# Last-layer token mixer: projection matmuls interleaved with the inverse transform, and reordered hand-over to the next sub-block

A Trainium2 kernel in raw Bass, reviewed for correctness before it was run.

## The reference

~~~python
import numpy as np
import jax
import jax.numpy as jnp
def _softmax(x, axis=-1):
    return jax.nn.softmax(x, axis=axis)
def _gelu(x):
    return jax.nn.gelu(x, approximate=True)
def _silu(x):
    return jax.nn.silu(x)
def _sigmoid(x):
    return jax.nn.sigmoid(x)
def _layernorm(x, axis=-1, eps=1e-05):
    m = jnp.mean(x, axis=axis, keepdims=True)
    v = jnp.var(x, axis=axis, keepdims=True)
    return (x - m) / jnp.sqrt(v + eps)
def _scatter_add(tgt, idx, src, axis=0):
    return tgt.at[idx].add(src)
def _segment_sum(src, seg, n):
    return jax.ops.segment_sum(src, seg, n)
kernel_name = 'mk_vit_tower_postln_d1_tok_img256_r4_9f76ac'
def setup_inputs(seed: int=0):
    np.random.seed(seed)
    _w = jnp.asarray
    def _rec_inputs():
        import jax
        import jax.numpy as jnp
        _rk = jax.random.key(seed)
        x = -0.000928989 + 1.00043 * jax.random.normal(jax.random.fold_in(_rk, 1), (64, 64, 64, 1), jnp.float32)
        return x
    x = _rec_inputs()
    def _L0_tok_setup():
        import jax, jax.numpy as jnp
        import numpy as np
        B, S, D_A, D_V, D_U, L, M1, M2 = (16, 64, 3, 32, 1, 4, 12, 12)
        MID = 4 * D_U
        def conv1x1(x, w, b):
            return jnp.einsum('bixy,oi->boxy', x, w) + b[None, :, None, None]
        def fourier_layer(x, fw_i):
            Bm, C, M, N = x.shape
            x_ft = jnp.fft.rfft2(x, s=(M, N), norm='ortho')
            w_lo = fw_i[0, ..., 0] + 1j * fw_i[0, ..., 1]
            w_hi = fw_i[1, ..., 0] + 1j * fw_i[1, ..., 1]
            lo = jnp.einsum('bixy,ioxy->boxy', x_ft[:, :, :M1, :M2], w_lo)
            hi = jnp.einsum('bixy,ioxy->boxy', x_ft[:, :, -M1:, :M2], w_hi)
            out_ft = jnp.zeros(x_ft.shape, dtype=x_ft.dtype)
            out_ft = out_ft.at[:, :, :M1, :M2].set(lo)
            out_ft = out_ft.at[:, :, -M1:, :M2].set(hi)
            return jnp.fft.irfft2(out_ft, s=(M, N), norm='ortho')
        def make_grid(b, sx, sy):
            gx = jnp.broadcast_to(jnp.linspace(0.0, 1.0, sx)[None, :, None], (b, sx, sy))
            gy = jnp.broadcast_to(jnp.linspace(0.0, 1.0, sy)[None, None, :], (b, sx, sy))
            return jnp.stack([gx, gy], axis=-1)
        key = jax.random.key(seed)
        ks = jax.random.split(key, 12)
        sc_v = 1.0 / np.sqrt(D_V)
        inp = {'x': jax.random.normal(ks[0], (B, S, S, D_A - 2), dtype=jnp.float32), 'p_w': jax.random.normal(ks[1], (D_V, D_A), dtype=jnp.float32) / np.sqrt(D_A), 'p_b': jnp.zeros((D_V,), dtype=jnp.float32), 'fw': jax.random.normal(ks[2], (L, 2, D_V, D_V, M1, M2, 2), dtype=jnp.float32) * sc_v, 'w1_w': jax.random.normal(ks[3], (L, D_V, D_V), dtype=jnp.float32) * sc_v, 'w1_b': jnp.zeros((L, D_V), dtype=jnp.float32), 'w2_w': jax.random.normal(ks[4], (L, D_V, D_V), dtype=jnp.float32) * sc_v, 'w2_b': jnp.zeros((L, D_V), dtype=jnp.float32), 'q1_w': jax.random.normal(ks[5], (MID, D_V), dtype=jnp.float32) * sc_v, 'q1_b': jnp.zeros((MID,), dtype=jnp.float32), 'q2_w': jax.random.normal(ks[6], (D_U, MID), dtype=jnp.float32) / np.sqrt(MID), 'q2_b': jnp.zeros((D_U,), dtype=jnp.float32)}
        return inp
    _L0_tok_all = _L0_tok_setup()
    _L0_tok_in = {k: v for k, v in _L0_tok_all.items() if k in ('p_w', 'p_b', 'fw', 'w1_w', 'w1_b', 'w2_w', 'w2_b', 'q1_w', 'q1_b', 'q2_w', 'q2_b')}
    del _L0_tok_all
    def _L0_attn_setup():
        import jax, jax.numpy as jnp
        import numpy as np
        U_DECAY = 0.97
        X_DECAY = 0.97
        LN_EPS = 1e-05
        L1_EPS = 1e-12
        def _ln(x):
            m = jnp.mean(x, axis=-1, keepdims=True)
            v = jnp.mean((x - m) ** 2, axis=-1, keepdims=True)
            return (x - m) * jax.lax.rsqrt(v + LN_EPS)
        key = jax.random.key(seed)
        k0, k1, k2, k3 = jax.random.split(key, 4)
        B, T, d, n = (8, 64, 64, 256)
        embeddings = jax.random.normal(k0, (B, T, d), dtype=jnp.float32)
        E = jax.random.normal(k1, (d, n), dtype=jnp.float32) / n ** 0.5
        Dx = jax.random.normal(k2, (n, d), dtype=jnp.float32) / d ** 0.5
        Dy = jax.random.normal(k3, (n, d), dtype=jnp.float32) / d ** 0.5
        return {'embeddings': embeddings, 'E': E, 'Dx': Dx, 'Dy': Dy}
    _L0_attn_all = _L0_attn_setup()
    _L0_attn_in = {k: v for k, v in _L0_attn_all.items() if k in ('E', 'Dx', 'Dy')}
    del _L0_attn_all
    def _L0_ffn_setup():
        import jax, jax.numpy as jnp
        import numpy as np
        DIM = 64
        HEADS = 8
        NUM_KEYS = 64
        NUM_KV = NUM_KEYS ** 2
        PK_TOPK = 16
        FINAL_TOPK = 16
        DIM_KEY = DIM // 2
        P = 2
        def _pk(x, Wq_pk, pk_keys):
            b, n, _ = x.shape
            q = (x @ Wq_pk).reshape(b, n, P, HEADS, DIM_KEY).transpose(2, 0, 1, 3, 4)
            sim = jnp.einsum('pbnhd,pkhd->pbnhk', q, pk_keys)
            scores, idx = jax.lax.top_k(sim, PK_TOPK)
            idx0 = idx[0]
            idx1 = idx[1] * NUM_KEYS
            index = (idx0[..., :, None] + idx1[..., None, :]).reshape(b, n, HEADS, PK_TOPK * PK_TOPK)
            score = (scores[0][..., :, None] + scores[1][..., None, :]).reshape(b, n, HEADS, PK_TOPK * PK_TOPK)
            final_scores, pk_idx = jax.lax.top_k(score, FINAL_TOPK)
            final_indices = jnp.take_along_axis(index, pk_idx, axis=-1)
            final_scores = jax.nn.softmax(final_scores, axis=-1)
            return (final_scores, final_indices)
        key = jax.random.key(seed)
        ks = jax.random.split(key, 7)
        b, n = (2, 256)
        std = 0.02
        x = jax.random.normal(ks[0], (b, n, DIM), dtype=jnp.float32)
        Wq_pk = jax.random.normal(ks[1], (DIM, P * HEADS * DIM_KEY), dtype=jnp.float32) * std
        pk_keys = jax.random.normal(ks[2], (P, NUM_KEYS, HEADS, DIM_KEY), dtype=jnp.float32) * std
        Wq = jax.random.normal(ks[3], (DIM, HEADS * DIM), dtype=jnp.float32) * std
        keys_table = jax.random.normal(ks[4], (NUM_KV * HEADS, DIM), dtype=jnp.float32) * std
        values_table = jax.random.normal(ks[5], (NUM_KV * HEADS, DIM), dtype=jnp.float32) * std
        Wo = jax.random.normal(ks[6], (DIM * HEADS, DIM), dtype=jnp.float32) * std
        return {'x': x, 'Wq_pk': Wq_pk, 'pk_keys': pk_keys, 'Wq': Wq, 'keys_table': keys_table, 'values_table': values_table, 'Wo': Wo}
    _L0_ffn_all = _L0_ffn_setup()
    _L0_ffn_in = {k: v for k, v in _L0_ffn_all.items() if k in ('Wq_pk', 'pk_keys', 'Wq', 'keys_table', 'values_table', 'Wo')}
    del _L0_ffn_all
    return {'x': x, 'L0_tok_p_w': _L0_tok_in['p_w'], 'L0_tok_p_b': _L0_tok_in['p_b'], 'L0_tok_fw': _L0_tok_in['fw'], 'L0_tok_w1_w': _L0_tok_in['w1_w'], 'L0_tok_w1_b': _L0_tok_in['w1_b'], 'L0_tok_w2_w': _L0_tok_in['w2_w'], 'L0_tok_w2_b': _L0_tok_in['w2_b'], 'L0_tok_q1_w': _L0_tok_in['q1_w'], 'L0_tok_q1_b': _L0_tok_in['q1_b'], 'L0_tok_q2_w': _L0_tok_in['q2_w'], 'L0_tok_q2_b': _L0_tok_in['q2_b'], 'L0_attn_E': _L0_attn_in['E'], 'L0_attn_Dx': _L0_attn_in['Dx'], 'L0_attn_Dy': _L0_attn_in['Dy'], 'L0_ffn_Wq_pk': _L0_ffn_in['Wq_pk'], 'L0_ffn_pk_keys': _L0_ffn_in['pk_keys'], 'L0_ffn_Wq': _L0_ffn_in['Wq'], 'L0_ffn_keys_table': _L0_ffn_in['keys_table'], 'L0_ffn_values_table': _L0_ffn_in['values_table'], 'L0_ffn_Wo': _L0_ffn_in['Wo']}
def reference(x, L0_tok_p_w, L0_tok_p_b, L0_tok_fw, L0_tok_w1_w, L0_tok_w1_b, L0_tok_w2_w, L0_tok_w2_b, L0_tok_q1_w, L0_tok_q1_b, L0_tok_q2_w, L0_tok_q2_b, L0_attn_E, L0_attn_Dx, L0_attn_Dy, L0_ffn_Wq_pk, L0_ffn_pk_keys, L0_ffn_Wq, L0_ffn_keys_table, L0_ffn_values_table, L0_ffn_Wo):
    import jax
    import jax.numpy as jnp
    def _L0_tok_ref(x, p_w, p_b, fw, w1_w, w1_b, w2_w, w2_b, q1_w, q1_b, q2_w, q2_b):
        import jax, jax.numpy as jnp
        import numpy as np
        B, S, D_A, D_V, D_U, L, M1, M2 = (16, 64, 3, 32, 1, 4, 12, 12)
        MID = 4 * D_U
        def conv1x1(x, w, b):
            return jnp.einsum('bixy,oi->boxy', x, w) + b[None, :, None, None]
        def fourier_layer(x, fw_i):
            Bm, C, M, N = x.shape
            x_ft = jnp.fft.rfft2(x, s=(M, N), norm='ortho')
            w_lo = fw_i[0, ..., 0] + 1j * fw_i[0, ..., 1]
            w_hi = fw_i[1, ..., 0] + 1j * fw_i[1, ..., 1]
            lo = jnp.einsum('bixy,ioxy->boxy', x_ft[:, :, :M1, :M2], w_lo)
            hi = jnp.einsum('bixy,ioxy->boxy', x_ft[:, :, -M1:, :M2], w_hi)
            out_ft = jnp.zeros(x_ft.shape, dtype=x_ft.dtype)
            out_ft = out_ft.at[:, :, :M1, :M2].set(lo)
            out_ft = out_ft.at[:, :, -M1:, :M2].set(hi)
            return jnp.fft.irfft2(out_ft, s=(M, N), norm='ortho')
        def make_grid(b, sx, sy):
            gx = jnp.broadcast_to(jnp.linspace(0.0, 1.0, sx)[None, :, None], (b, sx, sy))
            gy = jnp.broadcast_to(jnp.linspace(0.0, 1.0, sy)[None, None, :], (b, sx, sy))
            return jnp.stack([gx, gy], axis=-1)
        b, sx, sy = (x.shape[0], x.shape[1], x.shape[2])
        grid = make_grid(b, sx, sy)
        h = jnp.concatenate([x, grid], axis=-1)
        h = jnp.transpose(h, (0, 3, 1, 2))
        h = conv1x1(h, p_w, p_b)
        for i in range(L):
            x1 = fourier_layer(h, fw[i])
            x1 = jax.nn.relu(conv1x1(x1, w1_w[i], w1_b[i]))
            x1 = conv1x1(x1, w2_w[i], w2_b[i])
            h = h + x1
        h = conv1x1(h, q1_w, q1_b)
        h = jax.nn.relu(h)
        h = conv1x1(h, q2_w, q2_b)
        return jnp.squeeze(h)
    def _L0_attn_ref(embeddings, E, Dx, Dy):
        import jax, jax.numpy as jnp
        import numpy as np
        U_DECAY = 0.97
        X_DECAY = 0.97
        LN_EPS = 1e-05
        L1_EPS = 1e-12
        def _ln(x):
            m = jnp.mean(x, axis=-1, keepdims=True)
            v = jnp.mean((x - m) ** 2, axis=-1, keepdims=True)
            return (x - m) * jax.lax.rsqrt(v + LN_EPS)
        B, T, d = embeddings.shape
        n = E.shape[1]
        def step(carry, v_prev):
            x_state, rho = carry
            x_update = jax.nn.relu(v_prev @ Dx.T)
            x_t = X_DECAY * x_state + x_update
            x_t = x_t / jnp.maximum(jnp.sum(jnp.abs(x_t), axis=-1, keepdims=True), L1_EPS)
            a_star = jnp.einsum('bdn,bn->bd', rho, x_t)
            y_core = _ln(a_star) @ Dy.T
            y_t = jax.nn.relu(y_core) * jax.nn.relu(x_t)
            v_star = _ln(y_t @ E.T)
            rho_t = U_DECAY * rho + _ln(v_prev)[:, :, None] * x_t[:, None, :]
            return ((x_t, rho_t), v_star)
        x0 = jnp.zeros((B, n), dtype=embeddings.dtype)
        rho0 = jnp.zeros((B, d, n), dtype=embeddings.dtype)
        _, vs = jax.lax.scan(step, (x0, rho0), jnp.swapaxes(embeddings, 0, 1))
        return jnp.swapaxes(vs, 0, 1)
    def _L0_ffn_ref(x, Wq_pk, pk_keys, Wq, keys_table, values_table, Wo):
        import jax, jax.numpy as jnp
        import numpy as np
        DIM = 64
        HEADS = 8
        NUM_KEYS = 64
        NUM_KV = NUM_KEYS ** 2
        PK_TOPK = 16
        FINAL_TOPK = 16
        DIM_KEY = DIM // 2
        P = 2
        def _pk(x, Wq_pk, pk_keys):
            b, n, _ = x.shape
            q = (x @ Wq_pk).reshape(b, n, P, HEADS, DIM_KEY).transpose(2, 0, 1, 3, 4)
            sim = jnp.einsum('pbnhd,pkhd->pbnhk', q, pk_keys)
            scores, idx = jax.lax.top_k(sim, PK_TOPK)
            idx0 = idx[0]
            idx1 = idx[1] * NUM_KEYS
            index = (idx0[..., :, None] + idx1[..., None, :]).reshape(b, n, HEADS, PK_TOPK * PK_TOPK)
            score = (scores[0][..., :, None] + scores[1][..., None, :]).reshape(b, n, HEADS, PK_TOPK * PK_TOPK)
            final_scores, pk_idx = jax.lax.top_k(score, FINAL_TOPK)
            final_indices = jnp.take_along_axis(index, pk_idx, axis=-1)
            final_scores = jax.nn.softmax(final_scores, axis=-1)
            return (final_scores, final_indices)
        b, n, d = x.shape
        q = (x @ Wq).reshape(b, n, HEADS, DIM) * DIM ** (-0.5)
        kv_scores, indices = _pk(x, Wq_pk, pk_keys)
        offsets = jnp.arange(HEADS, dtype=indices.dtype) * NUM_KV
        ind = indices + offsets[None, None, :, None]
        k = jnp.einsum('bnhk,bnhkd->bnhd', kv_scores, keys_table[ind])
        v = jnp.einsum('bnhk,bnhkd->bnhd', kv_scores, values_table[ind])
        sim = jnp.einsum('bihd,bjhd->bhij', q, k)
        neg = -jnp.finfo(sim.dtype).max
        causal = jnp.tril(jnp.ones((n, n), dtype=bool))
        sim = jnp.where(causal, sim, neg)
        attn = jax.nn.softmax(sim, axis=-1)
        out = jnp.einsum('bhij,bjhd->bhid', attn, v)
        out = out.transpose(0, 2, 1, 3).reshape(b, n, HEADS * DIM)
        return out @ Wo
    h = _L0_tok_ref(x, L0_tok_p_w, L0_tok_p_b, L0_tok_fw, L0_tok_w1_w, L0_tok_w1_b, L0_tok_w2_w, L0_tok_w2_b, L0_tok_q1_w, L0_tok_q1_b, L0_tok_q2_w, L0_tok_q2_b)
    h = _layernorm(h + _L0_attn_ref(h, L0_attn_E, L0_attn_Dx, L0_attn_Dy), axis=-1)
    h = _layernorm(h + _L0_ffn_ref(h, L0_ffn_Wq_pk, L0_ffn_pk_keys, L0_ffn_Wq, L0_ffn_keys_table, L0_ffn_values_table, L0_ffn_Wo), axis=-1)
    return h
_drawn_inputs = setup_inputs
def setup_inputs(seed=0):
    import zlib
    import numpy as np
    out = dict(_drawn_inputs(seed))
    spreads = {'L0_tok_p_b': (0.0, 0.1),
     'L0_tok_w1_b': (0.0, 0.1),
     'L0_tok_w2_b': (0.0, 0.1),
     'L0_tok_q1_b': (0.0, 0.1)}
    factors = {'L0_ffn_Wq_pk': 8.0,
     'L0_ffn_pk_keys': 8.0,
     'L0_ffn_Wq': 64.0,
     'L0_ffn_keys_table': 64.0,
     'L0_ffn_values_table': 8.0,
     'L0_ffn_Wo': 8.0}
    for name, (base, spread) in spreads.items():
        noise = np.random.default_rng([zlib.crc32(name.encode()), seed]).standard_normal(out[name].shape)
        drawn = base * np.exp(spread * noise) if base else spread * noise
        out[name] = jnp.asarray(drawn.astype(out[name].dtype))
    for name, factor in factors.items():
        out[name] = (out[name] * factor).astype(out[name].dtype)
    return out
~~~

## The kernel before

This version passed the check below.

Parts that the change does not touch are left out, as marked.

~~~python
import numpy as np
import concourse.bass as bass
from concourse import mybir
from contextlib import ExitStack
F32 = mybir.dt.float32
U32 = mybir.dt.uint32
ALU = mybir.AluOpType
ACT = mybir.ActivationFunctionType
AX = mybir.AxisListType
B, S, C, L, MODES, MID = 64, 64, 32, 4, 12, 4
K1, K2 = 2 * MODES, MODES
NB = 16
CH = B // NB
BP = B // 2
TC = NB // 2
NM = MODES * K2
D = 64
N = 256
H, NK, TOPK, DK = 8, 64, 16, 32
DECAY = 0.97
NEG = -3.0e38
CAND = [(0, 1, 16), (1, 2, 8), (2, 3, 5), (3, 4, 4), (4, 5, 3), (5, 8, 2), (8, 16, 1)]
NC = sum((b - a) * n for a, b, n in CAND)
FILLS = [(m, x, min(3, 16 - x) if x < 12 else 2) for m in range(2) for x in (0, 3, 6, 9, 12, 14)]
def host_constants():
# ... lines 26 to 57 left out
    gridc = np.concatenate([np.tile(grid, 2)[:, None], np.tile(grid[None, :], (128, 1))], 1)
    out = dict(inv_x=inv_x, inv_y=inv_y, fwd_y=fwd_y, fwd_x=fwd_x, fwd_x0=fwd_x0, sign=sign, pmask=pmask,
               e_const=e.reshape(16, NB * NM), gridc=gridc)
    return {k: np.ascontiguousarray(v.astype(np.float32)) for k, v in out.items()}
def _dft(img, kx, ky):
    pos = np.arange(S)
    return np.exp(-2j * np.pi * np.outer(kx, pos) / S) @ img @ np.exp(-2j * np.pi * np.outer(pos, ky) / S) / S
def host_layout(x, L0_tok_p_w, L0_tok_p_b, L0_tok_fw, L0_tok_w1_w, L0_tok_w1_b, L0_tok_w2_w, L0_tok_w2_b,
                L0_tok_q1_w, L0_tok_q1_b, L0_tok_q2_w, L0_tok_q2_b):
# ... lines 67 to 79 left out
    a["w2rep"] = np.tile(L0_tok_w2_w, (1, 1, 4))
# ... lines 81 to 85 left out
    a["b2col"] = bias.reshape(L, 128, 3)[:, :, 2:3]
    pw = np.concatenate([L0_tok_p_w, L0_tok_p_b[:, None]], 1)
    p0 = np.zeros((4, 4, 4, C), np.float32)
    for q in range(4):
        p0[q, :, q] = pw.T
    a["p0"] = p0.reshape(16, 128)
    a["tail"] = np.concatenate([pw, L0_tok_q1_w.T, L0_tok_w2_b.T], 1)
    a["tailb"] = np.tile(np.concatenate([L0_tok_q1_b, L0_tok_q2_w[0], L0_tok_q2_b])[None], (128, 1))
    return {k: np.ascontiguousarray(v) for k, v in a.items()}
def ffn_constants():
    s, t = np.meshgrid(np.arange(S), np.arange(S), indexing="ij")
# ... lines 97 to 99 left out
    rowbase = np.tile((np.repeat(np.arange(H), TOPK) * NK * NK)[None], (128, 1))
    iota = np.tile(np.arange(NC)[None], (128, 1))
    return dict(masks=np.concatenate([np.tile(decay, (2, 1)), causal, rowbase, iota], 1).astype(np.float32))
def ffn_layout(L0_attn_E, L0_attn_Dx, L0_attn_Dy, L0_ffn_Wq_pk, L0_ffn_pk_keys, L0_ffn_Wq, L0_ffn_keys_table,
               L0_ffn_values_table, L0_ffn_Wo):
    a = dict(
        dxt=np.tile(L0_attn_Dx.T, (2, 1)), dyt=L0_attn_Dy.T,
# ... lines 107 to 110 left out
        kvtab=np.concatenate([L0_ffn_keys_table, L0_ffn_values_table], 1))
    return {k: np.ascontiguousarray(v) for k, v in a.items()}
ARENA = 53100
def vision_tower(nc, T, out):
    ctx = ExitStack()
    with ctx:
        arena = ctx.enter_context(nc.sbuf_tensor("arena", [128, ARENA], F32))
        bank = [ctx.enter_context(nc.psum_tensor(f"bank{i}", [128, 512], F32)) for i in range(8)]
        TB, RB, PB, FB = bank[0:2], bank[2:4], bank[4], bank[5:8]
        YB = TB[1:2] + RB
        gd = nc.dram_tensor("modes_mixed", (128, MODES, 4 * 96), F32, kind="Internal").ap()
        fr = nc.dram_tensor("modes_relu", (2, 96, 16, 96), F32, kind="Internal").ap()
        fx = nc.dram_tensor("modes_x", (2 * K1, B * K2), F32, kind="Internal").ap()
        used = [0]
        def sb(cols, rows=128):
            used[0] += cols
            assert used[0] <= ARENA, used[0]
            return arena[0:rows, used[0] - cols:used[0]]
        Wt = sb(NM * 2 * C)
        St = sb(NB * NM)
        Dt = sb(16 * 192, 96)
        TG = sb(2048)
        Tt = TG[0:96]
        Gc = TG[:, 0:768]
        Ft = sb(16 * 96, 96)
        Pt = sb(TC * S * MID)
        scratch = sb(4096 + 4096 + 1536)
        Rt = scratch[:, 0:4096]
        Yt = scratch[:, 4096:8192]
        Qt = scratch[:, 8192:9728]
# ... lines 141 to 145 left out
        Pj = hTc
        invx, invy, fwdy, fwdx = sb(128, 96), sb(256, 96), sb(48), sb(192)
        sign, pmask, gridc, ones = sb(2), sb(16), sb(65), sb(128)
        ipw = sb(144)
        ident, pw = ipw[:, 0:128], ipw[:, 128:144]
        w1t, w2t, w2r, dcb, b2c = sb(256), sb(128), sb(128, 32), sb(2), sb(1)
        p0, tail, tailb = sb(128, 16), sb(12, 32), sb(9)
        prod, cf, t4, base = sb(16, 32), sb(16), sb(4), sb(256)
        b2sum = sb(1, 32)
        X = scratch[:, 0:2048]
# ... lines 156 to 170 left out
        KV = sb(4 * 2048)
# ... lines 172 to 182 left out
        fwdx0 = scratch[0:64, 8448:8448 + 96]
        names = """const xload wld fxp fxq fxf fxs fxst swp swe cff prodd cfd base_d eload xcl s0f s0e s_rdy pinit
            w_in wa_in wb_in wfix w1fix dcfix pwf pw_e mixf g_e w1f gp_e gst drdy i1 t_e i2 r_e pf p_e xf x_e qf q_e ff f_e fst
            frt upf upd_e h_d xu_p xu_e cs_p cn th_p th_e rec cd gr_p gr_e a_p ln_in ln_out lt_p lt_e lnv_d la_d yc_p yc_e v_p h1ok
            fr_h fr_t fr_hT fr_s fr_se fr_q fr_qe b2f fch fdif fexp idx wch bch kt_p kt_e sm_p bdif bexp aw at_p at_e av_p av_e
            ot_p ot_e wo_p res_d lch rvv rst done out0 out1 id one passed""".split()
        s = {n: ctx.enter_context(nc.semaphore(n)) for n in names}
        slot = [ctx.enter_context(nc.semaphore(f"slot{i}")) for i in range(4)]
        CREDIT = ("i1", "f_e", "fst", "p_e", "res_d", "out0", "out1")
        NCONST = 22
# ... lines 193 to 195 left out
        def schedule(eng, p):
# ... lines 197 to 199 left out
            def chunk(c, more):
                with eng.Fori(0, L - 1) as l:
                    i, lam, mu = TC * c + 2 * l, L * c + L + l, (L - 1) * c + (L - 1) + l
                    space(lam, mu, (0,), l, c + 1)
                    weigh(i + 1, 1)
                    back(i, 0, i + 2)
                    front(i + 2, 0, 2 * l + 2, c + 1)
                    space(lam, mu, (1, 2, 3), l, c + 1)
                    weigh(i + 2, 0)
                    back(i + 1, 1, i + 3)
                    front(i + 3, 1, 2 * l + 3, c + 1)
                    update(lam, mu)
                    spectrum(lam + 1)
                i, lam = TC * c + TC - 2, L * c + 2 * L - 1
# ... lines 214 to 221 left out
                if more:
                    begin(c + 2)
                    spectrum(L * c + 2 * L, 0, 4)
                back(i + 1, 1, i + 3, True)
                if more:
                    front(i + 3, 1, 1, c + 2)
# ... lines 228 to 243 left out
            with eng.Fori(0, CH - 2) as c:
                chunk(c, True)
            chunk(CH - 2, False)
            i = BP - TC
            with eng.Fori(0, TC // 2 - 1) as n:
# ... lines 249 to 260 left out
        def _(sp):
# ... lines 262 to 264 left out
            for dst, n in ((fwdy, "fwd_y"), (fwdx[:, 0:96], 0), (fwdx[:, 96:192], 1), (sign, "sign"), (pmask, "pmask"),
                           (gridc, "gridc"), (p0, "p0"), (tail, "tail"), (tailb, "tailb"), (invx, "inv_x"), (invy, "inv_y"),
                           (masks[:, 0:320 + NC], "masks"), (dxt, "dxt"), (dyt, "dyt"), (et, "et"), (wqpk, "wqpk"), (pkk, "pkk"),
                           (wq, "wq"), (wo, "wo")):
# ... lines 269 to 277 left out
            def begin(c):
                if isinstance(c, int) and c == 0:
                    weights(0)
                    sp.wait_ge(s["fxs"], 2)
# ... lines 282 to 308 left out
            def modes_back(g):
                for q in range(2):
                    for ri in range(2):
                        for hf in range(2):
                            r0, d0 = ((q * 2 + ri) * 2 + hf) * MODES, hf * 64 + ri * 32 + q * 16
                            sp.dma_start(FRt[d0:d0 + 16, g * 1152:g * 1152 + 1152].rearrange("p (k c) -> p k c", k=MODES),
                                         fr[g, r0:r0 + MODES, :, :].rearrange("k o c -> o k c")).then_inc(s["frt"], 16)
            def space(lam, mu, subs, l, c):
                g = len(subs) // 2
                modes_in(lam, g)
                if mu is None or g == 0:
                    return
                weights(l + 1)
                sp.dma_start(w2t, one("w2bd", l)).then_inc(s["wb_in"], 16)
                sp.dma_start(b2c, one("b2col", l)).then_inc(s["wb_in"], 16)
                for g in range(2):
                    held(sp, "f_e", 4 * (2 * mu + g) + 4 + 1)
                    sp.dma_start(fr[g].rearrange("p o c -> p (o c)"), Ft).then_inc(s["fst"], 16)
                    if g == 0:
                        held(sp, "x_e", 12 * (4 * mu + 3) + 12)
                    held(sp, "fst", 16 * (2 * mu + g + 1) + 1)
                    modes_back(g)
            def back(i, k, fronts, edge=False):
                held(sp, "done", i + 1)
                sp.dma_start(out[bass.ds(i, 1)].rearrange("a p d -> (a p) d"), yt[:, k * 64:k * 64 + 64]).then_inc(s[f"out{k}"], 16)
# ... lines 334 to 337 left out
        def _(pe):
# ... lines 339 to 344 left out
            def start():
                pe.wait_ge(s["const"], 16 * NCONST)
                for f in range(2):
                    for k in range(8):
                        r = (f * 8 + k) * 64
                        last = mm(FB[f][0:64, k * 64:k * 64 + 64], wqpk[:, r:r + 64], pkk[:, r:r + 64], start=True, stop=True)
                    last.then_inc(s["swp"], 1)
                pe.wait_ge(s["xload"], 16)
                for f in range(4):
                    for k in range(8):
                        u = f * 8 + k
                        last = mm(bank[f][0:64, k * 48:k * 48 + 48], x_all[:, u * 64:u * 64 + 64], fwdy, start=True, stop=True)
                    last.then_inc(s["fxp"], 1)
                pe.wait_ge(s["prodd"], 1)
                mm(PB[:, 0:16], ones[0:32, :], prod, start=True, stop=True).then_inc(s["cff"], 1)
                xv = xq.rearrange("p (u r y) -> p u r y", r=2, y=K2)
                pe.wait_ge(s["fxq"], 4)
# ... lines 362 to 369 left out
            def begin(c):
                if isinstance(c, int) and c == 0:
                    start()
                pe.wait_ge(s["eload"], 80 * c + 80)
                for n in range(6):
                    if n >= 2:
                        pe.wait_ge(s["s0e"], 6 * c + n - 1)
                    mm(TB[n % 2][:, 0:384], p0, Et[:, n * 384:n * 384 + 384], start=True, stop=True).then_inc(s["s0f"], 1)
            def spectrum(lam, f0=0, f1=7):
                if f0 == 0:
                    pe.wait_ge(s["wa_in"], 48 * lam + 48)
                    held(pe, "p_e", 4 * lam + 1)
                    mm(PB[:, 0:4], w2r, tail[:, 4:8], start=True, stop=True).then_inc(s["pwf"], 1)
                    pe.wait_ge(s["s_rdy"], lam + 1)
                    held(pe, "wfix", lam + 1)
                for f in range(f0, f1):
                    if f < 6:
                        if f >= 2:
                            held(pe, "g_e", 6 * lam + f - 1)
                        for k in range(24):
                            for hf in range(2):
                                p = slice(64 * hf, 64 * hf + 64)
                                last = mm(TB[f % 2][p, k * 16:k * 16 + 16], Wv[p, f * 24 + k, :], Sv[p, :, 2 * f + k // K2, :, k % K2],
                                          start=True, stop=True)
                        last.then_inc(s["mixf"], 1)
                    if f >= 1:
                        pe.wait_ge(s["g_e"], 6 * lam + f)
                        if f == 1:
                            pe.wait_ge(s["w1fix"], lam + 1)
                        for v in range(2):
                            if f >= 2:
                                pe.wait_ge(s["gp_e"], 24 * lam + 4 * (f - 2) + 2 * v + 2)
                            mm(RB[v][:, 0:384], w1t[:, v * 128:v * 128 + 128], Gc[:, ((f - 1) % 2) * 384:((f - 1) % 2) * 384 + 384],
                               start=True, stop=True).then_inc(s["w1f"], 1)
            def x_back(lam, sub):
                u = 4 * lam + sub
                if sub % 2 == 0:
                    pe.wait_ge(s["drdy"], 128 * (2 * lam + sub // 2) + 128)
                for q in range(4):
                    if q >= 2:
                        pe.wait_ge(s["t_e"], 4 * u + q - 1)
                    for k in range(4):
                        last = mm(TB[q % 2][0:96, k * 128:k * 128 + 128], Dv[:, q * 4 + k, sub % 2, :], invx, start=True, stop=True)
                    last.then_inc(s["i1"], 1)
            def space(lam, mu, subs, l, c):
                x_back(lam, subs[0])
                for sub in subs:
                    u = 4 * lam + sub
                    pe.wait_ge(s["t_e"], 4 * u + 4)
                    w = None if mu is None else 4 * mu + sub
                    for f in range(8):
                        if f == 1 and mu is not None:
                            pe.wait_ge(s["f_e"], 2 * w + 1)
                        if f >= 3:
                            pe.wait_ge(s["r_e"], 8 * u + f - 2)
                        for k in range(2):
                            xq_ = 2 * f + k
                            last = mm(YB[f % 3][:, k * 256:k * 256 + 256], Tt[:, xq_ * 128:xq_ * 128 + 128], invy, start=True, stop=True)
                        last.then_inc(s["i2"], 1)
                    pe.wait_ge(s["p_e"], u + 1)
                    pe.wait_ge(s["pw_e"], lam + 1)
                    if sub == 0:
                        pe.wait_ge(s["pinit"], c + 1)
                    if mu is None:
                        mm(PB[:, :], ident, Pt[:, sub * 512:sub * 512 + 512], start=True, stop=False, skip_group_check=True)
                        pe.wait_ge(s["r_e"], 8 * u + 8)
                        for k in range(32):
                            m, x_ = k // 16, k % 16
                            last = mm(PB[:, k * 16:k * 16 + 16], Rt[:, x_ * 256 + m * 128:x_ * 256 + m * 128 + 128], pw,
                                      start=False, stop=k == 31, skip_group_check=True)
                        last.then_inc(s["pf"], 1)
                        if sub != subs[-1]:
                            x_back(lam, sub + 1)
                        continue
                    for f, (m, x0, n) in enumerate(FILLS):
                        if f < 3:
                            pe.wait_ge(s["r_e"], 8 * u + 6 + f)
                        else:
                            pe.wait_ge(s["x_e"], 12 * w + f - 2)
                        for k in range(n):
                            o = (x0 + k) * 256 + m * 128
                            last = mm(YB[(8 + f) % 3][:, k * 144:k * 144 + 144], Rt[:, o:o + 128], ipw, start=True, stop=True)
                        last.then_inc(s["xf"], 1)
                    for f in range(4):
                        m = f // 2
                        if f < 3:
                            pe.wait_ge(s["x_e"], 12 * w + (6, 11, 12)[f])
                        if f >= 2:
                            pe.wait_ge(s["q_e"], 4 * w + f - 1)
                        for k in range(8):
                            last = mm(TB[f % 2][:, k * 48:k * 48 + 48], Yv[:, m, :, (f % 2) * 8 + k], fwdy, start=True, stop=True)
                        last.then_inc(s["qf"], 1)
                    mm(PB[:, :], ident, Pt[:, sub * 512:sub * 512 + 512], start=True, stop=False)
                    mm(PB[:, :], ident, Pj, start=False, stop=True).then_inc(s["pf"], 1)
                    pe.wait_ge(s["q_e"], 4 * w + 4)
                    if sub != subs[-1]:
                        x_back(lam, sub + 1)
                    for m in range(2):
                        for r in range(2):
                            last = mm(RB[m][0:96, 0:384], fwdx[:, r * 96:r * 96 + 96], Qv[:, m, r], start=(r == 0), stop=(r == 1))
                        last.then_inc(s["ff"], 1)
            def update(lam, mu):
                pe.wait_ge(s["wb_in"], 32 * mu + 32)
                pe.wait_ge(s["f_e"], 2 * (4 * mu + 4) + 1)
                for n in range(6):
                    if n % 3 == 0:
                        pe.wait_ge(s["frt"], 256 * mu + 128 * (n // 3) + 128)
                    if n >= 2:
                        pe.wait_ge(s["upd_e"], 6 * mu + n - 1)
                    cols = slice(n * 384, n * 384 + 384)
                    mm(RB[n % 2][:, 0:384], ident, St[:, cols], start=True, stop=False)
                    mm(RB[n % 2][:, 0:384], w2t, FRt[:, cols], start=False, stop=True).then_inc(s["upf"], 1)
            def recur(c, tile):
                held(pe, "h_d", c + 1)
                B4 = TB + RB
                for f in range(4):
                    nh, b2 = f % 2, f // 2
                    mm(B4[f][:, :], dxt[64 * b2:64 * b2 + 64, nh * 128:nh * 128 + 128], hTc[64 * b2:64 * b2 + 64, :],
                       start=True, stop=True).then_inc(s["xu_p"], 1)
                held(pe, "h_d", c + 1)
                for u in range(TC):
                    for b2 in range(2):
                        p = slice(64 * b2, 64 * b2 + 64)
                        last = mm(PB[p, u * 64:u * 64 + 64], hTc[p, u * 64:u * 64 + 64], ident[p, 64 * b2:64 * b2 + 64], start=True, stop=True)
                last.then_inc(s["th_p"], 1)
                pe.wait_ge(s["one"], 1)
# ... lines 496 to 509 left out
                for u in range(TC):
                    for b2 in range(2):
                        p = slice(64 * b2, 64 * b2 + 64)
                        last = mm(RB[1][p, u * 64:u * 64 + 64], gm[p, u * 64:u * 64 + 64], lnv[p, u * 64:u * 64 + 64], start=True, stop=True)
                last.then_inc(s["a_p"], 1)
                held(pe, "la_d", c + 1)
                for f in range(2):
                    for k in range(4):
                        o = (4 * f + k) * 64
                        last = tr(TB[f][0:64, k * 128:k * 128 + 128], la[:, o:o + 64], ident)
                    last.then_inc(s["lt_p"], 1)
                pe.wait_ge(s["lt_e"], 2 * c + 2)
                for f in range(4):
                    nh, b2 = f % 2, f // 2
                    mm((RB + [PB] + TB)[f][:, :], dyt[:, nh * 128:nh * 128 + 128], laT[:, b2 * 512:b2 * 512 + 512], start=True, stop=True)\
                        .then_inc(s["yc_p"], 1)
                pe.wait_ge(s["yc_e"], 4 * c + 4)
# ... lines 527 to 533 left out
            def front(i, k, tile, chunks):
                held(pe, "fr_h", i + 1)
                tr(FB[0][0:64, 0:128], hs[:, k * 64:k * 64 + 64], ident).then_inc(s["fr_t"], 1)
                pe.wait_ge(s["fr_hT"], i + 1)
                if not isinstance(i, int) or i > 0:
                    pe.wait_ge(s["res_d"], i)
                for n in range(2):
                    last = mm(FB[1 + n][:, :], hsT, simw[:, n * 512:n * 512 + 512], start=True, stop=True)
                last.then_inc(s["fr_s"], 1)
                for n in range(4):
                    last = mm(FB[0][:, n * 128:n * 128 + 128], wq[:, n * 128:n * 128 + 128], hsT, start=True, stop=True)
                last.then_inc(s["fr_q"], 1)
            def back(i, k, fronts, edge=False):
                kvs = KVe if edge else KVs
                held(pe, "fr_qe", fronts)
                held(pe, "bch", BCH * i + 2 * H)
                for n in range(4):
                    last = tr(FB[0][:, n * 128:n * 128 + 128], kvs[:, n * 128:n * 128 + 128], ident)
                last.then_inc(s["kt_p"], 1)
                held(pe, "kt_e", i + 1)
                for h in range(H):
                    r, m = 64 * (h % 2), h // 2
                    last = mm(FB[1 + h % 2][:, m * 128:m * 128 + 128], qT[r:r + 64, k * 512 + m * 128:k * 512 + m * 128 + 128],
                              kT[r:r + 64, m * 128:m * 128 + 128], start=True, stop=True)
                last.then_inc(s["sm_p"], 1)
                held(pe, "aw", i + 1)
                for h in range(H):
                    last = tr(FB[1 + h // 4][:, (h % 4) * 128:(h % 4) * 128 + 128], sc[:, h * 128:h * 128 + 128], ident)
                last.then_inc(s["at_p"], 1)
                pe.wait_ge(s["at_e"], i + 1)
                for h in range(H):
                    a = 4 * (h % 2) + h // 2
                    last = mm(FB[0][:, h * 64:h * 64 + 64], at[:, a * 128:a * 128 + 128], kvs[:, 512 + h * 64:512 + h * 64 + 64],
                              start=True, stop=True)
                last.then_inc(s["av_p"], 1)
                pe.wait_ge(s["av_e"], i + 1)
                for n in range(4):
                    last = tr(FB[1][:, n * 128:n * 128 + 128], ao[:, n * 128:n * 128 + 128], ident)
                last.then_inc(s["ot_p"], 1)
                pe.wait_ge(s["ot_e"], i + 1)
# ... lines 574 to 578 left out
        def _(act):
            A_ = nc.scalar.activation
            def cp(o, i, f=ACT.Copy, **kw):
                return A_(o, i, f, **kw)
            Wn = Wt.rearrange("p (m r o) -> p m r o", m=NM, r=2)
            Gpv = Gp.rearrange("p (k u v y b) -> p k u v y b", k=MODES, u=4, v=2, y=K2)
            Tv = Tt.rearrange("p (x j s) -> p s j x", x=S, j=2)
            Fv = Ft.rearrange("p (o b y) -> p o b y", o=16, b=8)
            def begin(c):
                if isinstance(c, int) and c == 0:
                    for f in range(2):
                        act.wait_ge(s["swp"], f + 1)
# ... lines 591 to 595 left out
                        act.wait_ge(s["fxf"], f + 1)
                        cp(xm[:, f * 384:f * 384 + 384], TB[f][0:48, 0:384]).then_inc(s["fxs"], 1)
                for n in range(6):
                    act.wait_ge(s["s0f"], 6 * c + n + 1)
                    cp(St[:, n * 384:n * 384 + 384], TB[n % 2][:, 0:384]).then_inc(s["s0e" if n < 5 else "s_rdy"], 1)
                act.sem_inc(s["s0e"], 1)
            def spectrum(lam, f0=0, f1=7):
                if f0 == 0:
                    act.wait_ge(s["wa_in"], 48 * lam + 48)
                    cp(w1t[:, 128:256], w1t[:, 128:256], scale=sign[:, 1:2]).then_inc(s["w1fix"], 1)
                    cp(dcb[:, 0:1], dcb[:, 0:1], scale=float(S))
                    cp(dcb[:, 1:2], dcb[:, 1:2], scale=-float(S)).then_inc(s["dcfix"], 1)
                    act.wait_ge(s["w_in"], 16 * lam + 16)
                    cp(Wn[:, :, 0, :], Wn[:, :, 0, :], scale=sign[:, 0:1]).then_inc(s["wfix"], 1)
                    act.wait_ge(s["pwf"], lam + 1)
                    for x4 in range(4):
                        last = cp(pw[:, x4 * 4:x4 * 4 + 4], PB[:, 0:4], scale=pmask[:, x4 * 4:x4 * 4 + 1])
                    last.then_inc(s["pw_e"], 1)
                for f in range(f0, f1):
                    if f < 6:
                        act.wait_ge(s["mixf"], 6 * lam + f + 1)
                        if f >= 2:
                            act.wait_ge(s["w1f"], 12 * lam + 2 * (f - 2) + 2)
                        cp(Gc[:, (f % 2) * 384:(f % 2) * 384 + 384], TB[f % 2][:, 0:384]).then_inc(s["g_e"], 1)
                    if f >= 1:
                        for v in range(2):
                            act.wait_ge(s["w1f"], 12 * lam + 2 * (f - 1) + v + 1)
                            for kk in range(2):
                                kx = 2 * (f - 1) + kk
                                src = RB[v][:, kk * 192:kk * 192 + 192].rearrange("p (y u b) -> p y u b", y=K2, u=4)
                                dst = Gpv[:, kx, :, v].rearrange("p u y b -> p y u b")
                                if kx == 0:
                                    if v == 0:
                                        act.wait_ge(s["dcfix"], lam + 1)
                                    cp(dst[:, 0], src[:, 0], ACT.Identity, bias=dcb[:, v:v + 1])
                                    dst, src = dst[:, 1:K2], src[:, 1:K2]
                                cp(dst, src).then_inc(s["gp_e"], 1)
            def x_back(lam, sub):
                u = 4 * lam + sub
                for q in range(4):
                    act.wait_ge(s["i1"], 4 * u + q + 2)
                    cp(Tv[:, q * 4:q * 4 + 4], TB[q % 2][0:96, :].rearrange("p (s j x) -> p s j x", s=4, j=2)).then_inc(s["t_e"], 1)
            def space(lam, mu, subs, l, c):
                x_back(lam, subs[0])
                for sub in subs:
                    u = 4 * lam + sub
                    for f in range(8):
                        act.wait_ge(s["i2"], 8 * u + f + 1)
                        cp(Rt[:, f * 512:f * 512 + 512], YB[f % 3][:, :], ACT.Relu).then_inc(s["r_e"], 1)
                    if mu is None:
                        act.wait_ge(s["pf"], u + 1)
                        cp(Pt[:, sub * 512:sub * 512 + 512], PB[:, :]).then_inc(s["p_e"], 1)
                        if sub != subs[-1]:
                            x_back(lam, sub + 1)
                        continue
                    w = 4 * mu + sub
                    for f, (m, x0, n) in enumerate(FILLS):
                        act.wait_ge(s["xf"], 12 * w + f + 1)
                        both = YB[(8 + f) % 3][:, 0:n * 144].rearrange("p (s c) -> p s c", s=n)
                        y0, j0 = m * 2048 + x0 * 128, m * 256 + x0 * 16
                        cp(Yt[:, y0:y0 + n * 128].rearrange("p (s c) -> p s c", s=n), both[:, :, 0:128])
                        cp(Pj[:, j0:j0 + n * 16].rearrange("p (s c) -> p s c", s=n), both[:, :, 128:144]).then_inc(s["x_e"], 1)
                    for f in range(4):
                        act.wait_ge(s["qf"], 4 * w + f + 1)
                        cp(Qt[:, f * 384:f * 384 + 384], TB[f % 2][:, 0:384]).then_inc(s["q_e"], 1)
                    act.wait_ge(s["pf"], u + 1)
                    cp(Pt[:, sub * 512:sub * 512 + 512], PB[:, :]).then_inc(s["p_e"], 1)
                    if sub != subs[-1]:
                        x_back(lam, sub + 1)
                    for m in range(2):
                        act.wait_ge(s["ff"], 2 * w + m + 1)
                        if m == 0 and sub % 2 == 0:
                            act.wait_ge(s["fst"], 16 * (2 * mu + sub // 2) + 1)
                        b = (sub % 2) * 4 + 2 * m
                        cp(Fv[:, :, b:b + 2, :], RB[m][0:96, 0:384].rearrange("p (o b y) -> p o b y", o=16, b=2)).then_inc(s["f_e"], 1)
            def update(lam, mu):
                act.wait_ge(s["wb_in"], 32 * mu + 32)
                cp(b2c, b2c, scale=float(S)).then_inc(s["b2f"], 1)
                for n in range(6):
                    act.wait_ge(s["upf"], 6 * mu + n + 1)
                    cp(St[:, n * 384:n * 384 + 384], RB[n % 2][:, 0:384]).then_inc(s["upd_e"], 1)
                act.wait_ge(s["upd_e"], 6 * mu + 6)
                act.wait_ge(s["b2f"], mu + 1)
                dc = St.rearrange("p (g k b y) -> p g k b y", g=2, k=MODES, b=8)[:, :, 0, :, 0]
                cp(dc, dc, ACT.Identity, bias=b2c).then_inc(s["s_rdy"], 1)
            def recur(c, tile):
                B4 = TB + RB
                for f in range(4):
                    nh, b2 = f % 2, f // 2
                    act.wait_ge(s["xu_p"], 4 * c + f + 1)
                    cp(X[:, nh * 1024 + b2 * 512:nh * 1024 + b2 * 512 + 512], B4[f][:, :], ACT.Relu).then_inc(s["xu_e"], 1)
                act.wait_ge(s["th_p"], c + 1)
                cp(htok, PB[:, :]).then_inc(s["th_e"], 1)
                def root(n):
                    act.wait_ge(s["ln_in"], 4 * c + n)
                    cp(var, var, ACT.Sqrt).then_inc(s["ln_out"], 1)
                root(1)
                root(2)
                for f in range(2):
                    act.wait_ge(s["lt_p"], 2 * c + f + 1)
                    dst = laT.rearrange("p (b u t) -> p u b t", b=2, u=TC)[:, f * 4:f * 4 + 4]
                    cp(dst, TB[f][0:64, :].rearrange("p (u b t) -> p u b t", u=4, b=2)).then_inc(s["lt_e"], 1)
                root(3)
                root(4)
# ... lines 700 to 711 left out
            def weigh(i, k):
                act.wait_ge(s["fdif"], i + 1)
                cp(wt[:, k * 128:k * 128 + 128], Vt, ACT.Exp).then_inc(s["fexp"], 1)
            def back(i, k, fronts, edge=False):
                act.wait_ge(s["kt_p"], i + 1)
                cp(kT, FB[0][:, :]).then_inc(s["kt_e"], 1)
# ... lines 718 to 732 left out
        def _(dve):
            V = nc.vector
            def start():
# ... lines 736 to 744 left out
                dve.wait_ge(s["cff"], 1)
                V.tensor_copy(cf, PB[:, 0:16]).then_inc(s["cfd"], 1)
                dve.wait_ge(s["cfd"], 1)
                V.scalar_tensor_tensor(t4, cf[:, 8:12], gridc[:, 0:1], cf[:, 12:16], ALU.mult, ALU.add).then_inc(s["base_d"], 1)
# ... lines 749 to 755 left out
                dve.wait_ge(s["base_d"], 6)
            P4 = Pt.rearrange("p (n m) -> p n m", m=MID)
            Pb = Pt.rearrange("p (u c) -> p u c", u=TC)
            def begin(c):
                if isinstance(c, int) and c == 0:
                    start()
                else:
# ... lines 763 to 765 left out
                held(dve, "wch", WCH * c + 1)
                V.tensor_tensor(Pb, Pb, base.unsqueeze(1).to_broadcast([128, TC, 256]), ALU.add).then_inc(s["pinit"], 1)
            view = lambda a: a.rearrange("p (u d) -> p u d", d=D)
            wide = lambda a: a.unsqueeze(2).to_broadcast([128, TC, D])
            def recur(c, tile):
# ... lines 771 to 776 left out
                def layer_norm(dst, src):
# ... lines 778 to 785 left out
                    link(V.reciprocal(var, var))
                    return V.tensor_tensor(view(dst), view(dst), wide(var), ALU.mult)
                def meanwhile(h):
                    if tile is not None:
                        head_sum(tile, 1, h, KVe)
                dve.wait_ge(s["p_e"], 4 * L * (c + 1) + 1)
                link(V.scalar_tensor_tensor(P4, P4, 0.0, tailb[:, 4:8].unsqueeze(1).to_broadcast([128, TC * S, MID]), ALU.max, ALU.mult))
                link(V.tensor_reduce(hTc, P4, AX.X, ALU.add))
# ... lines 794 to 830 left out
                for f in range(4):
                    nh, b2 = f % 2, f // 2
                    dve.wait_ge(s["yc_p"], 4 * c + f + 1)
                    xs = X[:, nh * 1024 + b2 * 512:nh * 1024 + b2 * 512 + 512]
                    V.scalar_tensor_tensor(xs, (RB + [PB] + TB)[f][:, :], 0.0, xs, ALU.max, ALU.mult).then_inc(s["yc_e"], 1)
                meanwhile(7)
                dve.wait_ge(s["v_p"], c + 1)
# ... lines 838 to 863 left out
            def front(i, k, tile, chunks):
                front_a(i)
                if isinstance(i, int) and i == 0:
                    front_b(i, k)
            def front_a(i):
# ... lines 869 to 927 left out
            def sums(i, k):
                weights_of(i, k)
                for h in range(4):
                    head_sum(i, k, h, KVe)
            def back(i, k, fronts, edge=False):
                if edge:
                    front_b(i + 1, 1 - k)
                else:
                    weights_of(i, k)
                    for h in range(H):
                        if h == 4 and not (isinstance(i, int) and i == BP - 1):
                            front_b(i + 1, 1 - k)
                        head_sum(i, k, h, KVs)
# ... lines 941 to 973 left out
        def _(pool):
            nc.gpsimd.memset(ident, 0.0).then_inc(s["id"], 1)
            pool.wait_ge(s["id"], 1)
            nc.gpsimd.affine_select(out=ident, in_=ident, compare_op=ALU.not_equal, fill=1.0, base=0,
                                    pattern=[[-1, 128]], channel_multiplier=1).then_inc(s["id"], 1)
            def tile(i, k):
# ... lines 980 to 995 left out
FCHA, FCH, LCH, BCH, WCH = 5, 19, 13, 2 * H, 1
NREC = 168
def kernel(**inputs):
# ... lines 999 to 1002 left out
    arrays = {**host_constants(), **ffn_constants(), **host_layout(**mixer), **ffn_layout(**{k: v for k, v in x.items() if k not in mixer})}
    nc = bacc.Bacc("TRN2", target_bir_lowering=False, num_devices=1)
    T = {k: nc.dram_tensor(f"in_{k}", v.shape, mybir.dt.from_np(v.dtype), kind="ExternalInput").ap() for k, v in arrays.items()}
    out = nc.dram_tensor("out", (BP, 128, D), F32, kind="ExternalOutput").ap()
    vision_tower(nc, T, out)
    r = run_bass_kernel_spmd(nc, [{f"in_{k}": v for k, v in arrays.items()}], core_ids=[0])
    return r.results[0]["out"].reshape(B, S, S)
~~~

## The change

In the last Fourier layer (`mu is None`), the 32 small matmuls that project `Rt` through `pw` into `PB` used to wait until ScalarE had evacuated all eight inverse-transform fills. The change splits them into `project(f)`, run two fills behind the transform, so TensorE does useful work while ScalarE applies the ReLU. The next sub-block's `x_back` is issued before the last two projections on TensorE and before the `pf` wait on ScalarE, so both engines have work across the sub-block boundary. The waits on `p_e`, `pw_e` and `pinit` move ahead of the fills because `PB` is now opened earlier.

~~~diff
--- before.py
+++ after.py
@@ -416,31 +416,38 @@
                 for sub in subs:
                     u = 4 * lam + sub
                     pe.wait_ge(s["t_e"], 4 * u + 4)
                     w = None if mu is None else 4 * mu + sub
+                    def project(f):
+                        pe.wait_ge(s["r_e"], 8 * u + f + 1)
+                        for x_ in (2 * f, 2 * f + 1):
+                            for m in range(2):
+                                o = m * 256 + x_ * 16
+                                last = mm(PB[:, o:o + 16], Rt[:, x_ * 256 + m * 128:x_ * 256 + m * 128 + 128], pw,
+                                          start=False, stop=f == 7 and x_ == 15 and m == 1, skip_group_check=True)
+                        return last
+                    pe.wait_ge(s["p_e"], u + 1)
+                    pe.wait_ge(s["pw_e"], lam + 1)
+                    if sub == 0:
+                        pe.wait_ge(s["pinit"], c + 1)
+                    if mu is None:
+                        mm(PB[:, :], ident, Pt[:, sub * 512:sub * 512 + 512], start=True, stop=False, skip_group_check=True)
                     for f in range(8):
                         if f == 1 and mu is not None:
                             pe.wait_ge(s["f_e"], 2 * w + 1)
                         if f >= 3:
                             pe.wait_ge(s["r_e"], 8 * u + f - 2)
                         for k in range(2):
-                            xq_ = 2 * f + k
-                            last = mm(YB[f % 3][:, k * 256:k * 256 + 256], Tt[:, xq_ * 128:xq_ * 128 + 128], invy, start=True, stop=True)
+                            x_ = 2 * f + k
+                            last = mm(YB[f % 3][:, k * 256:k * 256 + 256], Tt[:, x_ * 128:x_ * 128 + 128], invy, start=True, stop=True)
                         last.then_inc(s["i2"], 1)
-                    pe.wait_ge(s["p_e"], u + 1)
-                    pe.wait_ge(s["pw_e"], lam + 1)
-                    if sub == 0:
-                        pe.wait_ge(s["pinit"], c + 1)
+                        if mu is None and f >= 2:
+                            project(f - 2)
                     if mu is None:
-                        mm(PB[:, :], ident, Pt[:, sub * 512:sub * 512 + 512], start=True, stop=False, skip_group_check=True)
-                        pe.wait_ge(s["r_e"], 8 * u + 8)
-                        for k in range(32):
-                            m, x_ = k // 16, k % 16
-                            last = mm(PB[:, k * 16:k * 16 + 16], Rt[:, x_ * 256 + m * 128:x_ * 256 + m * 128 + 128], pw,
-                                      start=False, stop=k == 31, skip_group_check=True)
-                        last.then_inc(s["pf"], 1)
                         if sub != subs[-1]:
                             x_back(lam, sub + 1)
+                        project(6)
+                        project(7).then_inc(s["pf"], 1)
                         continue
                     for f, (m, x0, n) in enumerate(FILLS):
                         if f < 3:
                             pe.wait_ge(s["r_e"], 8 * u + 6 + f)
@@ -642,12 +649,12 @@
                     for f in range(8):
                         act.wait_ge(s["i2"], 8 * u + f + 1)
                         cp(Rt[:, f * 512:f * 512 + 512], YB[f % 3][:, :], ACT.Relu).then_inc(s["r_e"], 1)
                     if mu is None:
+                        if sub != subs[-1]:
+                            x_back(lam, sub + 1)
                         act.wait_ge(s["pf"], u + 1)
                         cp(Pt[:, sub * 512:sub * 512 + 512], PB[:, :]).then_inc(s["p_e"], 1)
-                        if sub != subs[-1]:
-                            x_back(lam, sub + 1)
                         continue
                     w = 4 * mu + sub
                     for f, (m, x0, n) in enumerate(FILLS):
                         act.wait_ge(s["xf"], 12 * w + f + 1)
~~~

## The check

The check is the build for the chip, then a run in the instruction-level simulator with its race detector on. The run must end, and the outputs must be finite and agree with the reference within bounds. The ways it can end:

A. it passes
B. a data race: two accesses to the same memory (SBUF, PSUM or DRAM) that nothing orders, a PSUM bank conflict among them
C. a semaphore race: a wait that different increments can meet, or an increment or clear that is not ordered with a wait and can change what the wait sees
D. deadlock or hang: instructions wait on each other for ever, whether the build finds the cycle, the simulator stops, or the run times out
E. NaN or inf turns up in an output or on the way
F. wrong values: finite, but they differ from the reference by more than the check allows
G. a read of memory that was never written or still holds another tile's data, or an access out of bounds
H. the build refuses the kernel: no space, an operand or instruction that the hardware rules do not allow, or a check of the builder such as low-precision accumulation
I. the chip stops the program with an error

## The review, before the run

**Bank 1, shared by the fills and `x_back` (least trusted).** `TB = bank[0:2]` and `YB = TB[1:2] + RB`, so `YB[0]` and `TB[1]` are both bank 1. Fill f goes to `YB[f % 3]`, so fills 0, 3 and 6 use bank 1. ScalarE reads each with `cp(Rt[...], YB[f % 3][:, :], ACT.Relu).then_inc(s["r_e"], 1)`.

`r_e` is not in `CREDIT`, so fill 6 of sub-block u has been read only once `r_e` reaches 8u+7.

The old code waited `r_e >= 8*u + 8` before `x_back(lam, sub + 1)`, which freed all three `YB` banks. In the new code the loop ends with fill 7 and `project(5)`, whose wait is `8*u + f + 1` = 8u+6. That covers the reads of fills 0 to 5 only. `x_back` follows at once:

- q=0 writes `TB[0]`, bank 0, which is not a `YB` bank. Its last reader is covered by `t_e >= 4*u + 4`. Safe.
- q=1 writes `TB[1]`, bank 1. The `t_e` wait applies only for `q >= 2`. For an even new sub there is a `drdy` wait, which counts DMA loads; for an odd one, such as 2 to 3, there is no wait.
- q=2 waits for `t_e` of the new sub, which ScalarE raises after all eight ReLU copies. That is one step too late to protect q=1.

So TensorE's q=1 write and ScalarE's read of fill 6 are unordered. `i2` orders fill 6 before its read, but nothing orders the read before the overwrite. `project(6)`, which carries the needed wait of 8u+7, comes after `x_back`.

Timing may hide it: q=0 and `project(5)` take time while ScalarE copies 512 columns. That is not an ordering. The Trainium skill's page "PSUM — Partial Sum Buffer" says the hardware does not arbitrate such accesses and that guarding must be by bank and quadrant. A happens-before detector should report it at the first sub-to-sub step of a last layer.

The `mu is not None` path is safe: its `YB[0]` reuse waits for 8u+7 in the FILLS loop, and `x_back` follows later waits.

**`PB` accumulation.** The identity matmul with `start=True` writes all 512 columns and later projections use `start=False`. Fills and `x_back` touch banks 0 to 3 while `PB` is bank 4, so nothing clears its written-bits in between. The earlier contents (`pwf` result, previous sub) are read before `pw_e` and `p_e`, both waited for first. Safe.

**Projection indices.** Old `k = m*16 + x_` gave column `k*16`; new `o = m*256 + x_*16` is equal. `x_` in (2f, 2f+1) matches `Rt[:, f*512:f*512+512]`. All 32 pairs occur once. Safe.

**`Rt` reuse.** The next sub's ReLU copies wait for `i2` of the next sub, issued after `project(7)` on TensorE. Safe.

**`Tt` reuse.** ScalarE's next `x_back` copies wait for `i1`, which follows every i2 matmul reading `Tt`. Safe.

**Deadlock.** TensorE's q=2 and q=3 need `t_e` from ScalarE's `x_back`, now placed before its `pf` wait. `pf` follows from `project(7)`, and the next sub's `p_e` wait follows that copy. No cycle.

The earlier `pinit` wait depends on DVE `begin`, which precedes `space` in the visible schedule. `p_e >= u + 1` needs only the previous sub's copy, given the credit of one. Safe.

**Counts.** Per sub: `i2` 8, `r_e` 8, `i1` 4, `t_e` 4, `pf` 1, `p_e` 1, all unchanged.

**Numerics and build.** Same fp32 terms, slightly different order; no new shapes or dtypes. `project` is called within its own loop pass, so its closure over `u` is right.

Chances: A 6%, B 86%, C 2%, D 2%, E 0.5%, F 2%, G 0.5%, H 0.5%, I 0.5%.

Forecast: B.

## The result

The version failed with a data race.

~~~text
PsumBankConflict: PSUM bank conflict (core 0): PE WRITE(bank1) and the earlier Activation READ(bank1) both use PSUM bank 1, partitions 0-31, and nothing orders them: the earlier instruction is Activation instruction #738 and engine PE is only synchronized with Activation instructions through #737. Two engines may not access one 2048-byte PSUM bank within the same 32-partition quadrant at the same time, reads included and whether or not their bytes overlap (here partitions 0-127 on Activation and 0-95 on PE): the bank is one single-ported RAM per partition and the hardware does not arbitrate. On trn2 the NEFF runs to completion and NRT reports TRAINIUM_NC_ERROR_TYPE_PSUM_COLLISION (NRT_EXEC_COMPLETED_WITH_ERR, code 1004), a colliding read can return corrupted data and a colliding Activation or DVE write is mostly dropped; measured for every pairing of a PE write, an Activation read or write and a DVE read or write in one block, clean across quadrants and across banks. Order the two with a semaphore wait, or put them on different banks. (neuron-cc's scheduler fences such pairs, in a pass concourse does not run; Tile serializes the accesses to each PSUM bank.)
Prior Instruction I-8956 : ACT Activation wait:S[i2]>=111 out=[dt.float32@arena_set+23296:[[53100, 128], [1, 512]]] in=[dt.float32@bank1_set:[[512, 128], [1, 512]], 0, 1, 0] func=ActivationFunctionType.Relu  update:S[r_e]++1
Current Instruction I-2691 :  PE Matmult out=[dt.float32@bank1_set:[[512, 96], [1, 128]]] in=[dt.float32@arena_set+30976:[[53100, 96], [1, 128]], dt.float32@arena_set+12288:[[53100, 96], [1, 96]]] start_tensor_calc=True stop_tensor_calc=True tile_size=(128, 128) tile_position=(0, 0) 
~~~

## The repair

A later version passed the same check. Against the failing version:

~~~diff
--- before.py
+++ after.py
@@ -437,21 +437,21 @@
                         if f >= 3:
                             pe.wait_ge(s["r_e"], 8 * u + f - 2)
                         for k in range(2):
                             x_ = 2 * f + k
                             last = mm(YB[f % 3][:, k * 256:k * 256 + 256], Tt[:, x_ * 128:x_ * 128 + 128], invy, start=True, stop=True)
                         last.then_inc(s["i2"], 1)
                         if mu is None and f >= 2:
                             project(f - 2)
                     if mu is None:
+                        project(6)
                         if sub != subs[-1]:
                             x_back(lam, sub + 1)
-                        project(6)
                         project(7).then_inc(s["pf"], 1)
                         continue
                     for f, (m, x0, n) in enumerate(FILLS):
                         if f < 3:
                             pe.wait_ge(s["r_e"], 8 * u + 6 + f)
                         else:
                             pe.wait_ge(s["x_e"], 12 * w + f - 2)
                         for k in range(n):
                             o = (x0 + k) * 256 + m * 128
~~~

## Why

**The lines.** `TB = bank[0:2]` and `YB = TB[1:2] + RB`, so `TB[1]` and `YB[0]` are the same bank 1. Inverse-transform fill f goes to `YB[f % 3]`, so fill 6 lands in bank 1. ScalarE reads it with `cp(Rt[:, f * 512:f * 512 + 512], YB[f % 3][:, :], ACT.Relu).then_inc(s["r_e"], 1)`. That read is known to be done once `r_e` reaches 8u+7.

**The lost order.** The old last-layer branch waited `pe.wait_ge(s["r_e"], 8 * u + 8)` before `x_back(lam, sub + 1)`. That wait also freed bank 1, the one fill bank that `x_back` writes; bank 0 is covered by the earlier `t_e` wait of 4u+4.

The change split the wait over the `project(f)` calls, each with `8 * u + f + 1`. Inside the fill loop the last call is `project(5)`, which waits for 8u+6 and so covers fills 0 to 5. The failing version then ran `x_back(lam, sub + 1)` and only afterwards `project(6)`, which holds the 8u+7 wait.

In `x_back`, the q=0 matmuls write bank 0 and the q=1 matmuls write bank 1. The `t_e` wait starts at q=2, so nothing holds q=1 back until fill 6 has been read.

**Matching the message.**
- The Activation waits for `S[i2]>=111`. Since 8u+f+1 = 111, f = 6 and u = 13, and with u = 4·lam + sub that is lam 3, sub 1.
- Its output at arena column 23296 agrees. Adding up the visible `sb` calls puts `scratch` at 20224, and fill 6 of `Rt` starts 3072 columns later.
- The matmul's stationary operand is at 12288, and `Dt` starts at 11520. The offset 768 is 4·192, so `q*4+k` = 4 and `sub % 2` = 0: q = 1, k = 0, even next sub. This assumes `Dv` is laid out as 16 × 2 × 96, since its definition is left out.

So TensorE's q=1 write for sub 2 meets ScalarE's read of fill 6 of sub 1. TensorE is synchronized through Activation #737 while the read is #738. That fits fills 5 and 6 as consecutive copies, with `project(5)` as the last `r_e` wait. The `drdy` wait taken for sub 2 did not supply the order.

**The repair.** Moving `project(6)` ahead of `x_back` is the whole cure. Its `r_e` wait of 8u+7 precedes the bank-1 write in TensorE's program, which is a real ordering and not a silenced check.

`project(7)` may stay behind `x_back`. Fill 7 is in `YB[1]`, bank 2, which `x_back` does not touch, and the `PB` sum is in bank 4.

**Not part of the fault.** The new column index `o`, the rename to `x_` and the earlier `p_e`, `pw_e` and `pinit` waits play no part. Neither does ScalarE's earlier `x_back`. That move is needed: TensorE's `x_back` waits on `t_e` before it reaches `project(7)`, so ScalarE must not wait for `pf` first.

**Not settled.** The evidence does not show whether the failing run's values were already wrong, since the check stopped at the conflict and lists the read as the earlier access. It also does not show which `subs` the failing call received. The visible loop passes `(0,)` and `(1, 2, 3)`, which would make 1 to 2 the first step inside a call.

## On a chip

Yes, it can do harm: the Trainium skill's PSUM page says the hardware neither arbitrates nor stalls such accesses, and that an overlap raises `PSUM_COLLISION` and mostly corrupts the read. By the code, a TensorE write that lands before the read would also replace fill 6 on partitions 0-95 with the next sub-block's transform data. Whether the two overlap in time on a given run is not shown.

## The review in hindsight

The review named the fault and the letter. The deciding step was to list the bank aliases first and then set two numbers side by side: `project(5)` gives `r_e` 8u+6, while the read of fill 6 needs 8u+7. It also checked a candidate that might have saved the order, the `t_e` wait, and found it begins at q=2, one write too late. The message's operand addresses point at q=1 and fill 6, as it said.

One place was thinner than the rest. For an even next sub the review set the `drdy` wait aside as one that "counts DMA loads", without asking whether those loads were themselves ordered behind the ReLU copies. The reported step is 1 to 2, exactly where that wait applies, and the message shows it gave no such order. The DMA side that would settle this by reading is partly left out, so the odd step 2 to 3 was the firmer argument, and the review did cite it.

## What to carry to other kernels

When one coarse wait is split into finer ones to overlap work, list everything the coarse wait protected, including banks reused by code that comes after it. Write out which physical banks each alias covers, and for each reuse compare the count waited for so far with the count that frees the bank. The PSUM rule is per bank and quadrant, so a read by another engine must be ordered before the overwrite even if timing seems to leave room.
